# A change to a kernel

A Trainium2 kernel in raw Bass. Each change is traced through the code before it is run; then its result is given, and at the end why.

## The inputs

The reference program's inputs, by name, type and shape:

~~~text
L0_attn_x: float32 [2, 512, 256]
L0_attn_Wqkv: float32 [768, 256]
L0_attn_bqkv: float32 [768]
L0_attn_Wout: float32 [256, 256]
L0_attn_bout: float32 [256]
L0_ffn_router_w: float32 [8, 256]
L0_ffn_w_gate_up: float32 [8, 256, 1024]
L0_ffn_w_down: float32 [8, 512, 256]
L0_ffn_shared_gate_up: float32 [256, 1024]
L0_ffn_shared_down: float32 [512, 256]
~~~

## The kernel

This version passes the check below. Parts that the changes do not touch are left out, as marked.

~~~python
from contextlib import ExitStack
import concourse.bass as bass
from concourse import mybir
ALU = mybir.AluOpType
ACT = mybir.ActivationFunctionType
AX = mybir.AxisListType
F32 = mybir.dt.float32
F32R = mybir.dt.float32r
BF16 = mybir.dt.bfloat16
U32 = mybir.dt.uint32
PE_ENGINE = mybir.EngineType.PE
P = 128
# ... lines 13 to 31 stand in the diff
    NT = NB * S // P
    TB = S // P
    KC = D // P
    E, _, F2 = w_gate_up.shape
    F = F2 // 2
    FC = F // P
    SLOTS = NT + E - 1
    NG = 4
# ... lines 40 to 42 left out
    with ctx:
        def sem(name):
            return ctx.enter_context(nc.semaphore(name))
        BASE = 16512
        KB = 1024
        def at(name, shape, dt, offset):
            return nc.alloc_sbuf_tensor_at(name, shape, dt, offset=BASE + offset)
        x_sb = at("x_sb", [P, NT, D], F32, 0)
# ... lines 51 to 57 stand in the diff
        sgu_raw = at("sgu_raw", [P, KC, F2], F32, 32 * KB)
        sgu_lo = at("sgu_lo", [P, KC, F2], F32R, 32 * KB)
        sdn_raw = at("sdn_raw", [P, FC, D], F32, 40 * KB)
        sdn_lo = at("sdn_lo", [P, FC, D], F32R, 40 * KB)
# ... lines 62 to 68 left out
        v_sb = at("v_sb", [P, NT, H, 32], F32, 96 * KB)
        pT = at("pT", [P, 5, 1024], F32, 112 * KB)
        oT_sb = at("oT_sb", [P, 2, S], F32, 132 * KB)
        ysh_sb = at("ysh_sb", [P, NT, D], F32, 96 * KB)
# ... lines 73 to 99 left out
        ident = little("ident", [P, P], F32, 4)
# ... lines 101 to 118 left out
        lt_b = little("lt_b", [P, P], BF16, 2)
        ones_b = little("ones_b", [P, P], BF16, 2)
        logits = little("logits", [P, NT, E], F32, 4)
        top = little("top", [P, NT], F32, 4)
        hit = little("hit", [P, NT, E], F32, 4)
        onehot = little("onehot", [P, NT, E], F32, 4)
        onehot_b = little("onehot_b", [P, NT, E], BF16, 2)
        first = little("first", [P, NT], F32, 4)
        gate = little("gate", [P, NT], F32, 4)
# ... lines 128 to 137 left out
        pos_u = little("pos_u", [P, NT], U32, 4)
# ... lines 139 to 142 left out
        ps = ctx.enter_context(nc.psum_tensor("ps", [P, 8, 512], F32))
        st_ps = [ps[:, 2 * i:2 * i + 2, :] for i in range(2)]
        m_ps = [ps[:, 4 + i, :] for i in range(2)]
        o_ps = ps[:, 6, :]
        t_ps = ps[:, 7, :]
        xs_dram = nc.dram_tensor("xs_dram", (SLOTS * P, D), F32).ap()
        y_dram = nc.dram_tensor("y_dram", (SLOTS * P, D), F32).ap()
# ... lines 150 to 152 left out
        bo_loaded = sem("bo_loaded")
        wgu_loaded = sem("wgu_loaded")
# ... lines 155 to 162 left out
        var_ready = sem("var_ready")
        rstd_ready = sem("rstd_ready")
        norm_ready = sem("norm_ready")
# ... lines 166 to 169 left out
        m_reduced = sem("m_reduced")
        mT_filled = sem("mT_filled")
        mT_act = sem("mT_act")
        mT_dve = sem("mT_dve")
        max_placed = sem("max_placed")
        st_filled = sem("st_filled")
        exp_done = sem("exp_done")
        causal_done = sem("causal_done")
        pv_done = sem("pv_done")
        oT_copied = sem("oT_copied")
        o_filled = sem("o_filled")
        o_normed = sem("o_normed")
        sh_hi = sem("sh_hi")
        sh_lo = sem("sh_lo")
        post_filled = sem("post_filled")
        post_act = sem("post_act")
        post_dve = sem("post_dve")
        hT_hi_ready = sem("hT_hi_ready")
        hT_lo_ready = sem("hT_lo_ready")
        onehot_ready = sem("onehot_ready")
        top_ready = sem("top_ready")
        gate_ready = sem("gate_ready")
# ... lines 192 to 197 left out
        y_gathered = [sem(f"y_gathered{t}") for t in range(NT)]
# ... lines 199 to 201 left out
        for b in range(NB):
            prep_units += [(f"X{b}{kc}", "AD") for kc in range(KC)]
            prep_units += [(f"QK{b}{mt}", "AD") for mt in range(4)]
            prep_units += [(f"V{b}{i}", "D") for i in range(2)]
# ... lines 206 to 223 stand in the diff
                post_units += [(f"g{s + 1}", "A")]
            post_units += [(f"ht{s}", "D")]
            if s + 2 < SLOTS:
                post_units += [(f"xt{s + 2}", "A")]
# ... lines 228 to 235 stand in the diff
                    ([0, 2], 1), ([1, 3], 1), ([0, 2, 1, 3], 0)]
        def st_plan(u):
# ... lines 238 to 242 left out
        def pt_place(j, kt):
            for u in range(5):
                for j2, kt2, i, c in st_plan(u):
                    if (j2, kt2) == (j, kt):
                        return u, 512 * i + c
# ... lines 248 to 252 left out
        def _(sp):
# ... lines 254 to 256 left out
            sp.wait_ge(zero_ready, 1)
            sp.dma_start(xs_dram.rearrange("(s p) d -> p s d", p=P),
                         zero_sb[:, :].unsqueeze(1).to_broadcast([P, SLOTS, D])).then_inc(slots_zeroed, 16)
            sp.wait_ge(prep_filled, len(prep_units))
            sp.wait_ge(prep_dve, prep.emptied("SK17", "D"))
            sp.wait_ge(prep_act, prep.emptied("SK17", "A"))
            sp.wait_ge(slots_zeroed, 16)
            wgu_v = wgu_sb[:, :].rearrange("p (e k n) -> p e k n", e=E, k=KC)
            next_expert = 0
            def load_wgu(n):
                nonlocal next_expert
                for _ in range(n):
                    if next_expert < E:
                        sp.dma_start(wgu_v[:, next_expert, :, :],
                                     w_gate_up[next_expert].rearrange("(k p) n -> p k n", p=P)).then_inc(wgu_loaded, 16)
                        next_expert += 1
            for g in range(GROUPS):
                b, gi = divmod(g, NG)
                sp.wait_ge(mT_act, g + 1)
                sp.wait_ge(mT_dve, g + 1)
                for par in range(2):
                    for row, src in ((48, mT_hi), (49, mT_lo)):
                        r = 64 * par + row
                        dst = q_op[b][r:r + 1, 2 * gi:2 * gi + 2, :].bitcast(F32)
                        sp.dma_start(dst.rearrange("o j (t k) -> o (j t) k", k=P),
                                     src[8 * par:8 * par + 8, :].bitcast(F32)).then_inc(max_placed, 16)
                if g < 3:
                    load_wgu(2)
                if g == 5:
                    sp.wait_ge(st_filled, 5 * NG)
                    sp.dma_start(sgu_raw[:, :, :], shared_gate_up.rearrange("(k p) n -> p k n", p=P)).then_inc(shared_loaded, 16)
                    sp.dma_start(sdn_raw[:, :, :], shared_down.rearrange("(k p) n -> p k n", p=P)).then_inc(shared_loaded, 16)
                    load_wgu(2)
                    sp.dma_start(bo_bc[:, :], row_broadcast(bout, 0, D)).then_inc(bo_loaded, 16)
            sp.wait_ge(st_filled, 5 * GROUPS)
            wdn_v = wdn_sb[:, :].rearrange("p (e k n) -> p e k n", e=E, k=FC)
            for e in range(E):
                sp.dma_start(wdn_v[:, e, :, :], w_down[e].rearrange("(k p) n -> p k n", p=P)).then_inc(wdn_loaded, 16)
            sp.wait_ge(scattered, 16 * NT)
            def load_slots(s):
                if s >= 3:
                    sp.wait_ge(post_filled, post.filled(f"xt{s - 3}"))
                sp.dma_start(xin[:, s % 3, :], xs_dram[s * P:s * P + P, :]).then_inc(xin_loaded[s % 3], 16)
            for s in range(3):
                load_slots(s)
            for s in range(SLOTS):
                if s + 3 < SLOTS:
                    load_slots(s + 3)
                sp.wait_ge(post_act, post.emptied(f"dn{s}", "A"))
                sp.dma_start(y_dram[s * P:s * P + P, :], ysl[:, s % 2, :]).then_inc(y_stored[s % 2], 16)
            for t in range(NT):
                b, i = divmod(t, TB)
                sp.wait_ge(final_ready, t + 1)
                sp.dma_start(out[b, i * P:i * P + P, :], x_sb[:, t, :]).then_inc(out_stored, 16)
            sp.wait_ge(out_stored, 16 * NT)
        @block.gpsimd
        def _(pool):
            steps = 0
            def step(ins):
                nonlocal steps
                steps += 1
                ins.then_inc(pool_step, 1)
# ... lines 319 to 321 left out
            pool.wait_ge(pool_step, steps)
            step(pool.affine_select(out=ident[:, :], in_=ident[:, :], compare_op=ALU.not_equal, fill=1.0,
# ... lines 324 to 333 stand in the diff
            step(pool.memset(k_rows[:, :], 1.0))
            step(pool.memset(v_sb[:, :, :, 16:32], 1.0))
# ... lines 336 to 349 left out
            for r in (48, 49):
                pool.wait_ge(pool_step, steps)
                step(pool.affine_select(out=k_ones[:, :], in_=k_ones[:, :], compare_op=ALU.not_equal, fill=1.0,
# ... lines 353 to 359 stand in the diff
                    view = pT[:, u, :].rearrange("p (i c) -> p i c", i=2)[:, :, 0:P]
                    pattern = [[0, 2], [1, P]]
                elif u < 4:
                    view = pT[:, u, :].rearrange("p (i c) -> p i c", i=2)[:, :, 0:2 * P]
# ... lines 364 to 369 left out
            def shared_lo(n):
                for c in n:
# ... lines 372 to 377 left out
                    pool.tensor_tensor(o, r, h.bitcast(F32), ALU.subtract).then_inc(sh_lo, 1)
            for g in range(GROUPS):
                for u in range(5):
# ... lines 381 to 388 stand in the diff
            step(pool.memset(ones_b[:, :], 1.0))
# ... lines 390 to 392 left out
            step(pool.iota(slot_no[:, :], [[1, 16]], base=0, channel_multiplier=0, allow_small_or_imprecise_dtypes=True))
# ... lines 394 to 416 stand in the diff
            act.dma_start(wout_raw[:, :, :], Wout.rearrange("(r p) d -> p r d", p=P)).then_inc(w_loaded, 16)
# ... lines 418 to 420 left out
            def prep_unit(name, out_ap, in_ap, **kw):
                act.wait_ge(prep_filled, prep.filled(name))
# ... lines 423 to 427 left out
            act.wait_ge(prep_filled, prep.filled("RW"))
# ... lines 429 to 431 left out
            for b in range(NB):
# ... lines 433 to 437 left out
                for p in range(8):
                    if p % 2 == 0:
                        prep_unit(f"SQ{b}{p}", q_op[b][:, p, :], ps[:, prep.bank(f"SQ{b}{p}"), :])
                    prep_unit(f"SK{b}{p}", k_op[b][0][:, p, :], ps[:, prep.bank(f"SK{b}{p}"), :],
                              bias=k_ones[:, 0:1], scale=k_rows[:, 0:1])
            def exps(g, u):
# ... lines 444 to 454 stand in the diff
            def max_hi(g):
                act.wait_ge(mT_filled, g + 1)
                if g >= 1:
                    act.wait_ge(max_placed, 64 * g)
                act.activation(mT_hi[:, :], t_ps[0:16, 0:P], ACT.Copy, scale=-1.0).then_inc(mT_act, 1)
            def shared_hi(cs):
                for c in cs:
                    act.wait_ge(shared_loaded, 32)
                    if c < 4:
                        k, half = divmod(c, 2)
                        o, r = (w[:, k, 512 * half:512 * half + 512] for w in (sgu_hi, sgu_raw))
# ... lines 466 to 493 stand in the diff
                act.wait_ge(post_dve, post.emptied(f"U{b}{ft}", "D"))
# ... lines 495 to 518 stand in the diff
                post_unit(f"xt{s}", xinT[:, s % 2, :, :].rearrange("p k t -> p (k t)"),
                          ps[:, post.bank(f"xt{s}"), 0:KC * P])
            def slot_silu(s):
                if s >= 2:
                    act.wait_ge(post_dve, post.emptied(f"u{s - 2}", "D"))
                else:
                    act.wait_ge(post_dve, post.emptied(f"U1{FC - 2 + s}", "D"))
# ... lines 526 to 538 left out
        def _(dve):
            steps = 0
            def step(ins):
                nonlocal steps
                steps += 1
                return ins.then_inc(dve_step, 1)
            def settle():
                dve.wait_ge(dve_step, steps)
            norms = 0
# ... lines 548 to 613 left out
            def maxima(g, banks):
                for i in banks:
                    heads, qt = m_plan()[i]
                    n = M_BANKS * g + i
                    w = P * (qt + 1)
                    dve.wait_ge(m_filled, n + 1)
                    if g >= 2:
                        dve.wait_ge(mT_filled, g - 1)
                    c = 4 * MT_ORDER[heads[0]] + qt
                    dve.tensor_reduce(rmax[:, g % 2, c:c + 4 * (len(heads) - 1) + 1:4],
                                      m_ps[n % 2][:, 0:w * len(heads)].rearrange("p (h c) -> p h c", c=w),
                                      AX.X, ALU.max).then_inc(m_reduced, 1)
            def max_lo(g):
                dve.wait_ge(mT_act, g + 1)
                dve.scalar_tensor_tensor(out=mT_lo[:, :], in0=t_ps[0:16, 0:P], scalar=-1.0,
                                         in1=mT_hi[:, :].bitcast(F32), op0=ALU.mult, op1=ALU.subtract) \
                    .then_inc(mT_dve, 1)
            def normalise(g):
                b, gi = divmod(g, NG)
                dve.wait_ge(o_filled, g + 1)
                blocks = t_ps.rearrange("p (q j c) -> p q j c", q=TB, j=4)
                settle()
                step(dve.reciprocal(orec[:, :].rearrange("p (q j) -> p q j", j=4), blocks[:, :, :, HD]))
                settle()
                dst = tok_sb[:, TB * b:TB * b + TB, 64 * gi:64 * gi + 64].rearrange("p q (j d) -> p q j d", d=HD)
# ... lines 639 to 660 stand in the diff
                    dve.wait_ge(post_filled, post.filled(name))
                    dve.tensor_tensor(tok_sb[:, t:t + 2, :], ps[:, post.bank(name), :].rearrange("p (t d) -> p t d", t=2),
# ... lines 663 to 670 stand in the diff
                for t in batch_tiles(b):
# ... lines 672 to 680 stand in the diff
                dve.wait_ge(post_act, post.emptied(f"G{b}{ft}", "A"))
                if ft >= 2 or b:
                    dve.wait_ge(hT_hi_ready, FC * b + ft - 1)
                    dve.wait_ge(hT_lo_ready, FC * b + ft - 1)
                dve.tensor_tensor(h_sb[:, ft % 2, :], ps[:, post.bank(name), :], silu_sb[:, ft % 2, :], ALU.mult) \
                    .then_inc(post_dve, 1)
            def shared_hidden_lo(b, ft):
                dve.wait_ge(hT_hi_ready, FC * b + ft + 1)
                dve.tensor_tensor(hT_lo[:, ft, :], h_sb[:, ft % 2, :], hT_hi[:, ft, :].bitcast(F32), ALU.subtract) \
                    .then_inc(hT_lo_ready, 1)
            def routing():
                e_bc = [P, NT, E]
                dve.wait_ge(post_dve, post.emptied("R1", "D"))
                dve.wait_ge(rconsts_ready, 1)
                dve.tensor_reduce(top[:, :], logits[:, :, :], AX.X, ALU.max).then_inc(top_ready, 1)
                dve.wait_ge(top_ready, 1)
                step(dve.tensor_tensor(hit[:, :, :], logits[:, :, :], top[:, :].unsqueeze(2).to_broadcast(e_bc), ALU.is_equal))
                settle()
                step(dve.tensor_tensor(hit[:, :, :], hit[:, :, :], desc[:, :].unsqueeze(1).to_broadcast(e_bc), ALU.mult))
                settle()
                step(dve.tensor_reduce(first[:, :], hit[:, :, :], AX.X, ALU.max))
                settle()
                step(dve.tensor_tensor(onehot[:, :, :], hit[:, :, :], first[:, :].unsqueeze(2).to_broadcast(e_bc), ALU.is_equal))
                settle()
                dve.tensor_copy(onehot_b[:, :, :], onehot[:, :, :]).then_inc(onehot_ready, 1)
            def slots():
                dve.wait_ge(post_filled, post.filled("RK"))
                bank = ps[:, post.bank("RK"), :]
                ranks = bank[:, 0:NT * E].rearrange("p (t e) -> p t e", e=E)
# ... lines 710 to 726 left out
                dve.tensor_copy(pos_u[:, :], pos_f[:, :]).then_inc(pos_ready, 1)
# ... lines 728 to 731 left out
                settle()
                dve.tensor_scalar(own_u[:, :], own_f[:, :], float(E - 1), None, ALU.min).then_inc(owner_ready, 1)
                dve.wait_ge(gate_ready, 1)
# ... lines 735 to 758 stand in the diff
                dve.wait_ge(post_act, post.emptied(f"g{s}", "A"))
                if s >= 2:
                    dve.wait_ge(post_filled, post.filled(f"ht{s - 2}"))
                else:
                    dve.wait_ge(hT_lo_ready, NB * FC)
                dve.tensor_tensor(h_sb[:, s % 2, :], ps[:, post.bank(name), :], silu_sb[:, s % 2, :], ALU.mult) \
                    .then_inc(post_dve, 1)
            slot_mul(0)
            for s in range(SLOTS):
                name = f"ht{s}"
                dve.wait_ge(post_filled, post.filled(name))
                if s >= 2:
                    dve.wait_ge(post_filled, post.filled(f"dn{s - 2}"))
                dve.tensor_copy(rhT[:, s % 2, :, :].rearrange("p k t -> p (k t)"), ps[:, post.bank(name), :]) \
# ... lines 773 to 787 stand in the diff
                for t in (2 * i, 2 * i + 1):
                    dve.tensor_tensor(x_sb[:, t, :], x_sb[:, t, :], ysh_sb[:, t, :], ALU.add).then_inc(final_ready, 1)
        @block.tensor
        def _(pe):
            def mm(o, lhsT, rhs, start, stop):
                return pe.matmul(o, lhsT, rhs, start=start, stop=stop)
# ... lines 794 to 825 left out
            def hl(hi, lo, *index):
                return hi[index], lo[index]
            every = slice(None)
            for b in range(NB):
                toks = slice(S * b, S * b + S)
# ... lines 831 to 856 left out
            def m_scores(g, banks):
                b, gi = divmod(g, NG)
                for i in banks:
                    heads, qt = m_plan()[i]
                    n = M_BANKS * g + i
                    if n >= 2:
                        pe.wait_ge(m_reduced, n - 1)
                    w = P * (qt + 1)
                    for k, j in enumerate(heads):
                        pair = 2 * gi + j // 2
                        mm(m_ps[n % 2][:, w * k:w * k + w], q_op[b][:, pair, qt * P:qt * P + P],
                           k_op[b][j % 2][:, pair, 0:w], k == 0, False)
                    for k in range(len(heads)):
                        last = mm(m_ps[n % 2][:, w * k + w - P:w * k + w], ident_b[:, :], mask2[:, 0, :],
                                  False, k == len(heads) - 1)
# ... lines 872 to 879 stand in the diff
                n = 5 * g + u
                if u == 0:
                    pe.wait_ge(max_placed, 64 * (g + 1))
                if n >= 2:
                    pe.wait_ge(exp_done, n - 1)
                opened = set()
                plan = st_plan(u)
                for k, (j, kt, i, c) in enumerate(plan):
                    pair = 2 * gi + j // 2
                    w = S - kt * P
                    closes = all(i2 != i for _, _, i2, _ in plan[k + 1:])
                    last = mm(st_ps[n % 2][:, i, c:c + w], k_op[b][j % 2][:, pair, kt * P:kt * P + P],
# ... lines 892 to 913 stand in the diff
                    last = pe.transpose(t_ps[:, P * qt:P * qt + P], oT_sb[:, g % 2, P * qt:P * qt + P], ident[:, :])
# ... lines 915 to 949 stand in the diff
                    for engine, s in (("A", post_act), ("D", post_dve)):
# ... lines 951 to 964 stand in the diff
                    for n in range(2):
                        t = TB * b + 2 * i + n
                        last = split_mm(bank[:, D * n:D * n + D],
# ... lines 968 to 981 stand in the diff
                    t = TB * b + i
                    last = split_mm(bank[:, E * i:E * i + E],
# ... lines 984 to 1005 stand in the diff
                    for n in range(2):
                        c = P * (2 * i + n)
                        last = split_mm(bank[:, D * n:D * n + D],
# ... lines 1009 to 1014 stand in the diff
            def owner(s):
                return nc.values_load(own_u[0:1, s:s + 1], engines=(PE_ENGINE,), min_val=0, max_val=E - 1,
                                      skip_runtime_bounds_check_because="own_u is clamped to 0..E-1 when it is written")
            def slot_xT(s):
# ... lines 1019 to 1022 left out
                last.then_inc(post_filled, 1)
# ... lines 1024 to 1077 left out
~~~

## The check

Each version is built for the chip and then run in the instruction-level simulator with its race detector on. The run must end, and the outputs must be finite and agree with the reference within bounds. A version can fail by a data race, a semaphore race, a deadlock, NaN or inf, wrong values, a read of memory that it has not written, or a refusal by the build. The simulator fills memory that was never written with NaN and refuses most reads of bytes that still belong to an earlier tile. The race detector takes semaphore waits and drains, with what follows from them, as order. Queue order serves between TensorE's matmuls and transposes, except in the row-tile case below; on another engine it does not order a compute instruction's write after an earlier compute instruction's read, whatever the distance. It also counts as data races, when nothing orders them, two engines on one PSUM bank and 32-partition quadrant, reads included; two matmuls from different row tiles of one tiling mode into one bank and quadrant; and two Pool instructions in which different Q7 cores both read or both write the same 16 partitions, the cores being counted from each operand's start partition. A wait on an engine's compute instruction covers its earlier compute instructions. Most reads of SBUF or PSUM bytes last written under another tensor's name are refused, padding included.

## Change 1, to the kernel above

~~~diff
--- before.py
+++ after.py
@@ -13,19 +13,21 @@
 NEG = -1e30
 EPS = 1e-5
 class Banks:
-    def __init__(self, units):
+    def __init__(self, units, n_first=0, first=()):
         self.names = [n for n, _ in units]
         self.index = {n: i for i, n in enumerate(self.names)}
         self.who = dict(units)
+        self.banks = [first[i % len(first)] if i < n_first else i % 8 for i in range(len(units))]
     def bank(self, name):
-        return self.index[name] % 8
+        return self.banks[self.index[name]]
     def filled(self, name):
         return self.index[name] + 1
     def emptied(self, name, engine):
         return sum(engine in self.who[n] for n in self.names[: self.index[name] + 1])
     def before(self, name):
-        i = self.index[name] - 8
-        return self.names[i] if i >= 0 else None
+        i = self.index[name]
+        same = [j for j in range(i) if self.banks[j] == self.banks[i]]
+        return self.names[same[-1]] if same else None
 def build_block(nc, x, Wqkv, bqkv, Wout, bout, router_w, w_gate_up, w_down, shared_gate_up, shared_down, out):
     NB, S, D = x.shape
     H, HD = 16, 16
@@ -51,7 +53,6 @@
         tok_sb = at("tok_sb", [P, NT, D], F32, 8 * KB)
         tT_hi = at("tT_hi", [P, KC, NT * P], F32R, 16 * KB)
         tT_lo = at("tT_lo", [P, KC, NT * P], F32R, 24 * KB)
-        yg_sb = at("yg_sb", [P, NT, D], F32, 16 * KB)
         q_op = [at(f"q_op{b}", [P, 8, S], F32R, (32 + 32 * b) * KB) for b in range(NB)]
         k_op = [[at(f"k_even{b}", [P, 8, S], F32R, (48 + 32 * b) * KB),
                  at(f"k_odd{b}", [P, 8, S], F32R, (188, 16)[b] * KB)] for b in range(NB)]
@@ -206,18 +207,19 @@
             for p in range(8):
                 prep_units += [(f"SQ{b}{p}", "D" if p % 2 else "A"), (f"SK{b}{p}", "AD")]
         prep = Banks(prep_units)
-        post_units = []
-        for b in range(NB):
-            post_units += [(f"A{b}{kc}", "AD") for kc in range(KC)]
-            post_units += [(f"OP{b}{i}", "D") for i in range(2)]
-        for b in range(NB):
-            post_units += [(f"X{b}{kc}", "AD") for kc in range(KC)]
-            post_units += [(f"R{b}", "D")]
-            if b == 1:
-                post_units += [("RK", "D")]
-            for ft in range(FC):
-                post_units += [(f"G{b}{ft}", "A"), (f"U{b}{ft}", "D")]
-            post_units += [(f"DN{b}{i}", "A") for i in range(2)]
+        def attn_out_units(b):
+            return [(f"A{b}{kc}", "AD") for kc in range(KC)] + [(f"OP{b}{i}", "D") for i in range(2)]
+        def router_units(b):
+            return [(f"X{b}{kc}", "AD") for kc in range(KC)] + [(f"R{b}", "D")]
+        def hidden_units(b, fts):
+            return [(f"{n}{b}{ft}", who) for ft in fts for n, who in (("G", "A"), ("U", "D"))]
+        def down_units(b):
+            return [(f"DN{b}{i}", "A") for i in range(2)]
+        post_units = attn_out_units(0) + router_units(0)
+        n_early = len(post_units)
+        post_units += hidden_units(0, [0]) + attn_out_units(1)[:2] + hidden_units(0, [1]) + attn_out_units(1)[2:]
+        post_units += hidden_units(0, [2, 3]) + down_units(0) + router_units(1)
+        post_units += hidden_units(1, [0]) + [("RK", "D")] + hidden_units(1, [1, 2, 3]) + down_units(1)
         post_units += [("xt0", "A"), ("g0", "A"), ("u0", "D"), ("xt1", "A")]
         for s in range(SLOTS):
             if s + 1 < SLOTS:
@@ -228,8 +230,9 @@
             if s + 1 < SLOTS:
                 post_units += [(f"u{s + 1}", "D")]
             post_units += [(f"dn{s}", "A")]
-        post = Banks(post_units)
+        post = Banks(post_units, n_early, (4, 5))
         GROUPS = NB * NG
+        LAG = 3
         M_BANKS = 11
         def m_plan():
             return [([0], 3), ([1], 3), ([2], 3), ([3], 3), ([0], 2), ([1], 2), ([2], 2), ([3], 2),
@@ -324,10 +327,13 @@
                                     base=0, pattern=[[-1, P]], channel_multiplier=1))
             pool.wait_ge(pool_step, steps)
             pool.memset(k_ones[:, :], 0.0).then_inc(consts_ready, 1)
-            def rstd_of(n, tiles):
-                pool.wait_ge(var_ready, n + 1)
+            norms = 0
+            def rstd_of(tiles):
+                nonlocal norms
+                norms += 1
+                pool.wait_ge(var_ready, norms)
                 pool.tensor_tensor(rstd[:, tiles], var_e[:, tiles], mhalf[:, tiles], ALU.pow).then_inc(rstd_ready, 1)
-            rstd_of(0, slice(0, TB))
+            rstd_of(slice(0, TB))
             step(pool.memset(sel[:, :, :, :].bitcast(F32), 0.0))
             step(pool.memset(mask2[:, :, :], 0.0))
             step(pool.memset(ident_b[:, :], 0.0))
@@ -353,7 +359,7 @@
                                         base=-r, pattern=[[-64, 2]], channel_multiplier=1))
             pool.wait_ge(pool_step, steps)
             pool.memset(rmax[:, :, :], 0.0).then_inc(consts_ready, 1)
-            rstd_of(1, slice(TB, 2 * TB))
+            rstd_of(slice(TB, 2 * TB))
             def causal(g, u):
                 pool.wait_ge(exp_done, 5 * g + u + 1)
                 if u < 2:
@@ -381,8 +387,10 @@
                     causal(g, u)
                 if g == 5:
                     shared_lo([0, 1])
+                    rstd_of(slice(0, TB))
                 if g == 6:
                     shared_lo([2, 3])
+                    rstd_of(slice(0, TB))
             shared_lo([4, 5])
             pool.wait_ge(o_filled, GROUPS)
             step(pool.memset(lt_b[:, :], 1.0))
@@ -394,23 +402,22 @@
             pool.wait_ge(pool_step, steps)
             pool.affine_select(out=lt_b[:, :], in_=lt_b[:, :], compare_op=ALU.is_gt, fill=0.0, base=0,
                                pattern=[[1, P]], channel_multiplier=-1).then_inc(rconsts_ready, 1)
-            for n in range(2, 2 + 2 * NB):
-                b = (n - 2) % NB
-                rstd_of(n, slice(TB * b, TB * b + TB))
+            rstd_of(slice(TB, 2 * TB))
+            rstd_of(slice(TB, 2 * TB))
             pool.wait_ge(slots_zeroed, 16)
             pool.wait_ge(pos_ready, 1)
             for t in range(NT):
                 pool.wait_ge(gated_ready, t + 1)
                 pool.indirect_dma_start(xs_dram, bass.IndirectOffsetOnAxis(pos_u[:, t:t + 1], 0),
                                         tok_sb[:, t, :], None).then_inc(scattered, 16)
+            pool.wait_ge(post_act, post.emptied("DN11", "A"))
             pool.wait_ge(y_stored[0], 16 * ((SLOTS + 1) // 2))
             pool.wait_ge(y_stored[1], 16 * (SLOTS // 2))
             for t in range(NT):
-                pool.indirect_dma_start(yg_sb[:, t, :], None, y_dram,
-                                        bass.IndirectOffsetOnAxis(pos_u[:, t:t + 1], 0)).then_inc(y_gathered[t], 16)
-            for n in range(2 + 2 * NB, 2 + 2 * NB + NT // 2):
-                t = 2 * (n - 2 - 2 * NB)
-                rstd_of(n, slice(t, t + 2))
+                pool.indirect_dma_start(ysh_sb[:, t, :], None, y_dram, bass.IndirectOffsetOnAxis(pos_u[:, t:t + 1], 0),
+                                        compute_op=ALU.add).then_inc(y_gathered[t], 16)
+            for t in range(0, NT, 2):
+                rstd_of(slice(t, t + 2))
         @block.scalar
         def _(act):
             act.dma_start(wqkv_raw[:, :, :], Wqkv.rearrange("(r p) d -> p r d", p=P)).then_inc(w_loaded, 16)
@@ -444,11 +451,11 @@
                 n = 5 * g + u
                 act.wait_ge(st_filled, n + 1)
                 if g >= 1:
-                    act.wait_ge(pv_done, 3 * (g - 1) + (1, 1, 2, 2, 3)[u])
+                    act.wait_ge(pv_done, 4 * (g - 1) + (1, 1, 3, 3, 4)[u])
                 act.activation(pT[:, u, :], st_ps[n % 2].rearrange("p i c -> p (i c)"), ACT.Exp, scale=SCALE) \
                     .then_inc(exp_done, 1)
             def oT_copy(g):
-                act.wait_ge(pv_done, 3 * g + 3)
+                act.wait_ge(pv_done, 4 * g + 4)
                 if g >= 2:
                     act.wait_ge(o_filled, g - 1)
                 act.activation(oT_sb[:, g % 2, :], o_ps, ACT.Copy).then_inc(oT_copied, 1)
@@ -466,28 +473,31 @@
                     else:
                         o, r = (w[:, 2 * (c - 4):2 * (c - 4) + 2, :] for w in (sdn_hi, sdn_raw))
                     act.activation(o, r, ACT.Copy).then_inc(sh_hi, 1)
-            for s in range(GROUPS + 3):
-                if 0 <= s - 2 < GROUPS:
-                    exps(s - 2, 0)
-                if 0 <= s - 3 < GROUPS:
-                    oT_copy(s - 3)
-                if 0 <= s - 1 < GROUPS:
-                    max_hi(s - 1)
-                if 0 <= s - 2 < GROUPS:
-                    for u in range(1, 5):
-                        exps(s - 2, u)
-                if s == 7:
-                    shared_hi([0, 1])
-                if s == 8:
-                    shared_hi([2, 3])
-                if s == 9:
-                    shared_hi([4, 5])
             def post_unit(name, out_ap, in_ap, func=ACT.Copy):
                 act.wait_ge(post_filled, post.filled(name))
                 return act.activation(out_ap, in_ap, func).then_inc(post_act, 1)
-            for b in range(NB):
+            def transposed_hi(b, name):
                 for kc in range(KC):
-                    post_unit(f"A{b}{kc}", tT_hi[:, kc, S * b:S * b + S], ps[:, post.bank(f"A{b}{kc}"), :])
+                    post_unit(f"{name}{b}{kc}", tT_hi[:, kc, S * b:S * b + S], ps[:, post.bank(f"{name}{b}{kc}"), :])
+            for s in range(GROUPS + LAG + 1):
+                e = s - LAG
+                if 0 <= e < GROUPS:
+                    exps(e, 0)
+                if 0 <= e - 1 < GROUPS:
+                    oT_copy(e - 1)
+                if 0 <= s - 1 < GROUPS:
+                    max_hi(s - 1)
+                if 0 <= e < GROUPS:
+                    for u in range(1, 5):
+                        exps(e, u)
+                if s == GROUPS:
+                    transposed_hi(0, "A")
+                    shared_hi([0, 1])
+                if s == GROUPS + 1:
+                    shared_hi([2, 3])
+                if s == GROUPS + 2:
+                    shared_hi([4, 5])
+                    transposed_hi(0, "X")
             def shared_hidden(b, ft):
                 post_unit(f"G{b}{ft}", silu_sb[:, ft % 2, :], ps[:, post.bank(f"G{b}{ft}"), :], ACT.Silu)
             def shared_hidden_hi(b, ft):
@@ -495,24 +505,30 @@
                 if b == 1:
                     act.wait_ge(post_filled, post.filled("DN01"))
                 act.activation(hT_hi[:, ft, :], h_sb[:, ft % 2, :], ACT.Copy).then_inc(hT_hi_ready, 1)
-            for b in range(NB):
-                for kc in range(KC):
-                    post_unit(f"X{b}{kc}", tT_hi[:, kc, S * b:S * b + S], ps[:, post.bank(f"X{b}{kc}"), :])
-                if b == 1:
-                    act.wait_ge(top_ready, 1)
-                    act.activation(gate[:, :], top[:, :], ACT.Sigmoid).then_inc(gate_ready, 1)
-                for ft in range(FC):
+            def shared_units(b, fts):
+                for ft in fts:
                     if b or ft >= 2:
                         bb, ff = (b, ft - 2) if ft >= 2 else (b - 1, ft + 2)
                         act.wait_ge(post_dve, post.emptied(f"U{bb}{ff}", "D"))
                     shared_hidden(b, ft)
                     if ft >= 1:
                         shared_hidden_hi(b, ft - 1)
-                shared_hidden_hi(b, FC - 1)
+                    if ft == FC - 1:
+                        shared_hidden_hi(b, ft)
+            def shared_down(b):
                 for i in range(2):
                     name = f"DN{b}{i}"
                     post_unit(name, ysh_sb[:, TB * b + 2 * i:TB * b + 2 * i + 2, :].rearrange("p t d -> p (t d)"),
                               ps[:, post.bank(name), :])
+            shared_units(0, [0])
+            transposed_hi(1, "A")
+            shared_units(0, [1, 2, 3])
+            shared_down(0)
+            transposed_hi(1, "X")
+            act.wait_ge(top_ready, 1)
+            act.activation(gate[:, :], top[:, :], ACT.Sigmoid).then_inc(gate_ready, 1)
+            shared_units(1, [0, 1, 2, 3])
+            shared_down(1)
             def slot_xT(s):
                 if s >= 2:
                     act.wait_ge(post_filled, post.filled(f"u{s - 2}"))
@@ -639,22 +655,14 @@
                 dve.tensor_tensor(dst, blocks[:, :, :, 0:HD],
                                   orec[:, :].rearrange("p (q j) -> p q j", j=4).unsqueeze(3).to_broadcast([P, TB, 4, HD]),
                                   ALU.mult).then_inc(o_normed, 1)
-            for s in range(GROUPS + 3):
-                if 0 <= s - 1 < GROUPS:
-                    max_lo(s - 1)
-                if s < GROUPS:
-                    maxima(s, range(0, 9))
-                if 0 <= s - 3 < GROUPS:
-                    normalise(s - 3)
-                if s < GROUPS:
-                    maxima(s, range(9, M_BANKS))
-            dve.wait_ge(bo_loaded, 16)
-            for b in range(NB):
+            def transposed_lo(b, name):
                 for kc in range(KC):
-                    name = f"A{b}{kc}"
-                    dve.wait_ge(post_act, post.emptied(name, "A"))
-                    dve.tensor_tensor(tT_lo[:, kc, S * b:S * b + S], ps[:, post.bank(name), :],
+                    unit = f"{name}{b}{kc}"
+                    dve.wait_ge(post_act, post.emptied(unit, "A"))
+                    dve.tensor_tensor(tT_lo[:, kc, S * b:S * b + S], ps[:, post.bank(unit), :],
                                       tT_hi[:, kc, S * b:S * b + S].bitcast(F32), ALU.subtract).then_inc(post_dve, 1)
+            def projected(b):
+                dve.wait_ge(bo_loaded, 16)
                 for i in range(2):
                     name = f"OP{b}{i}"
                     t = TB * b + 2 * i
@@ -663,8 +671,8 @@
                                       bo_bc[:, :].unsqueeze(1).to_broadcast([P, 2, D]), ALU.add).then_inc(post_dve, 1)
                 dve.wait_ge(post_dve, post.emptied(f"OP{b}1", "D"))
                 norm_stats(tok_sb, batch_tiles(b))
-            for b in range(NB):
-                dve.wait_ge(rstd_ready, NB + b + 1)
+            def residual(b):
+                dve.wait_ge(rstd_ready, norms)
                 for t in batch_tiles(b):
                     step(norm_apply(tok_sb, tok_sb, t))
                 settle()
@@ -672,9 +680,34 @@
                     step(dve.tensor_tensor(x_sb[:, t, :], x_sb[:, t, :], tok_sb[:, t, :], ALU.add))
                 settle()
                 norm_stats(x_sb, batch_tiles(b))
-                dve.wait_ge(rstd_ready, 2 * NB + b + 1)
+            def second_norm(b):
+                dve.wait_ge(rstd_ready, norms)
                 for t in batch_tiles(b):
                     norm_apply(tok_sb, x_sb, t).then_inc(norm_ready, 1)
+            def take_logits(b):
+                name = f"R{b}"
+                dve.wait_ge(post_filled, post.filled(name))
+                dve.tensor_copy(logits[:, TB * b:TB * b + TB, :].rearrange("p t e -> p (t e)"),
+                                ps[:, post.bank(name), 0:TB * E]).then_inc(post_dve, 1)
+            for s in range(GROUPS + LAG + 1):
+                if s < GROUPS:
+                    maxima(s, range(0, 3))
+                if 0 <= s - 1 < GROUPS:
+                    max_lo(s - 1)
+                if s < GROUPS:
+                    maxima(s, range(3, 9))
+                if 0 <= s - LAG - 1 < GROUPS:
+                    normalise(s - LAG - 1)
+                if s < GROUPS:
+                    maxima(s, range(9, M_BANKS))
+                if s == GROUPS:
+                    transposed_lo(0, "A")
+                    projected(0)
+                if s == GROUPS + 1:
+                    residual(0)
+                if s == GROUPS + 2:
+                    second_norm(0)
+                    transposed_lo(0, "X")
             def shared_hidden(b, ft):
                 name = f"U{b}{ft}"
                 dve.wait_ge(post_filled, post.filled(name))
@@ -735,24 +768,28 @@
                 for t in range(NT):
                     dve.tensor_scalar(tok_sb[:, t, :], tok_sb[:, t, :], gate[:, t:t + 1], None, ALU.mult) \
                         .then_inc(gated_ready, 1)
-            for b in range(NB):
-                for kc in range(KC):
-                    name = f"X{b}{kc}"
-                    dve.wait_ge(post_act, post.emptied(name, "A"))
-                    dve.tensor_tensor(tT_lo[:, kc, S * b:S * b + S], ps[:, post.bank(name), :],
-                                      tT_hi[:, kc, S * b:S * b + S].bitcast(F32), ALU.subtract).then_inc(post_dve, 1)
-                name = f"R{b}"
-                dve.wait_ge(post_filled, post.filled(name))
-                dve.tensor_copy(logits[:, TB * b:TB * b + TB, :].rearrange("p t e -> p (t e)"),
-                                ps[:, post.bank(name), 0:TB * E]).then_inc(post_dve, 1)
-                if b == 1:
-                    routing()
-                    slots()
-                for ft in range(FC):
+            def shared_units(b, fts):
+                for ft in fts:
                     shared_hidden(b, ft)
                     if ft >= 1:
                         shared_hidden_lo(b, ft - 1)
-                shared_hidden_lo(b, FC - 1)
+                    if ft == FC - 1:
+                        shared_hidden_lo(b, ft)
+            take_logits(0)
+            shared_units(0, [0])
+            transposed_lo(1, "A")
+            shared_units(0, [1])
+            projected(1)
+            shared_units(0, [2])
+            residual(1)
+            shared_units(0, [3])
+            second_norm(1)
+            transposed_lo(1, "X")
+            take_logits(1)
+            routing()
+            shared_units(1, [0])
+            slots()
+            shared_units(1, [1, 2, 3])
             def slot_mul(s):
                 name = f"u{s}"
                 dve.wait_ge(post_filled, post.filled(name))
@@ -773,15 +810,12 @@
                     .then_inc(post_dve, 1)
                 if s + 1 < SLOTS:
                     slot_mul(s + 1)
-            dve.wait_ge(post_act, post.emptied("DN11", "A"))
             for i in range(NT // 2):
                 for t in (2 * i, 2 * i + 1):
                     dve.wait_ge(y_gathered[t], 16)
-                    step(dve.tensor_tensor(ysh_sb[:, t, :], ysh_sb[:, t, :], yg_sb[:, t, :], ALU.add))
-                settle()
                 norm_stats(ysh_sb, [2 * i, 2 * i + 1])
             for i in range(NT // 2):
-                dve.wait_ge(rstd_ready, 3 * NB + i + 1)
+                dve.wait_ge(rstd_ready, norms - NT // 2 + i + 1)
                 for t in (2 * i, 2 * i + 1):
                     step(norm_apply(ysh_sb, ysh_sb, t))
                 settle()
@@ -872,8 +906,8 @@
                     last.then_inc(m_filled, 1)
             def max_transpose(g):
                 pe.wait_ge(m_reduced, M_BANKS * (g + 1))
-                if g >= 3:
-                    pe.wait_ge(o_normed, g - 2)
+                if g >= LAG + 1:
+                    pe.wait_ge(o_normed, g - LAG)
                 pe.transpose(t_ps[0:16, 0:P], rmax[:, g % 2, :], ident[:, :]).then_inc(mT_filled, 1)
             def st_scores(g, u):
                 b, gi = divmod(g, NG)
@@ -892,22 +926,20 @@
                               q_op[b][:, pair, kt * P:S], i not in opened, closes)
                     opened.add(i)
                 last.then_inc(st_filled, 1)
-            def pv(g, kts, units):
+            def pv(g, kt, units):
                 b, gi = divmod(g, NG)
                 pe.wait_ge(causal_done, 5 * g + units)
-                if kts[0] == 0 and g >= 1:
+                if kt == 0 and g >= 1:
                     pe.wait_ge(oT_copied, g)
-                for kt in kts:
-                    for j in range(4):
-                        u, c = pt_place(j, kt)
-                        w = S - kt * P
-                        last = pe.matmul(o_ps[32 * j:32 * j + 32, kt * P:S], v_sb[:, TB * b + kt, 4 * gi + j, :],
-                                         pT[:, u, c:c + w], start=kt == 0, stop=kt == 2,
-                                         tile_position=(0, 32 * j))
+                for j in range(4):
+                    u, c = pt_place(j, kt)
+                    w = S - kt * P
+                    last = pe.matmul(o_ps[32 * j:32 * j + 32, kt * P:S], v_sb[:, TB * b + kt, 4 * gi + j, :],
+                                     pT[:, u, c:c + w], start=kt == 0, stop=kt == 2, tile_position=(0, 32 * j))
                 last.then_inc(pv_done, 1)
             def o_transposes(g):
                 pe.wait_ge(oT_copied, g + 1)
-                pe.wait_ge(mT_dve, min(g + 3, GROUPS))
+                pe.wait_ge(mT_dve, min(g + LAG + 1, GROUPS))
                 if g >= 1:
                     pe.wait_ge(o_normed, g)
                 for qt in range(TB):
@@ -915,35 +947,6 @@
                 last.then_inc(o_filled, 1)
             pe.wait_ge(prep_dve, prep.emptied("SK17", "D"))
             pe.wait_ge(prep_act, prep.emptied("SK17", "A"))
-            for s in range(GROUPS + 3):
-                e, m = s - 2, s
-                on_e, on_m = 0 <= e < GROUPS, m < GROUPS
-                if on_e:
-                    st_scores(e, 0)
-                if 0 <= s - 3 < GROUPS:
-                    pv(s - 3, (2,), 5)
-                if 0 <= s - 1 < GROUPS:
-                    max_transpose(s - 1)
-                if on_m:
-                    m_scores(m, range(0, 3))
-                if on_e:
-                    st_scores(e, 1)
-                if on_m:
-                    m_scores(m, range(3, 6))
-                if on_e:
-                    pv(e, (0,), 2)
-                    st_scores(e, 2)
-                if on_m:
-                    m_scores(m, range(6, 9))
-                if 0 <= s - 3 < GROUPS:
-                    o_transposes(s - 3)
-                if on_e:
-                    st_scores(e, 3)
-                if on_m:
-                    m_scores(m, range(9, M_BANKS))
-                if on_e:
-                    st_scores(e, 4)
-                    pv(e, (1, 3), 4)
             def enter_post(name):
                 prev = post.before(name)
                 if prev:
@@ -951,14 +954,13 @@
                         if engine in post.who[prev]:
                             pe.wait_ge(s, post.emptied(prev, engine))
                 return ps[:, post.bank(name), :]
-            pe.wait_ge(o_normed, GROUPS)
-            pe.wait_ge(exp_done, 5 * GROUPS)
-            for b in range(NB):
+            def transposed(b, name):
                 for kc in range(KC):
-                    bank = enter_post(f"A{b}{kc}")
+                    bank = enter_post(f"{name}{b}{kc}")
                     for i in range(TB):
                         last = pe.transpose(bank[:, P * i:P * i + P], tok_sb[:, TB * b + i, kc * P:kc * P + P], ident[:, :])
                     last.then_inc(post_filled, 1)
+            def out_projection(b):
                 for i in range(2):
                     bank = enter_post(f"OP{b}{i}")
                     pe.wait_ge(post_dve, post.emptied(f"A{b}1", "D"))
@@ -968,14 +970,7 @@
                                         [(hl(tT_hi, tT_lo, every, kc, slice(t * P, t * P + P)),
                                           hl(woT_hi, woT_lo, every, kc, every)) for kc in range(KC)])
                     last.then_inc(post_filled, 1)
-            for b in range(NB):
-                toks = slice(S * b, S * b + S)
-                pe.wait_ge(norm_ready, TB * NB + TB * (b + 1))
-                for kc in range(KC):
-                    bank = enter_post(f"X{b}{kc}")
-                    for i in range(TB):
-                        last = pe.transpose(bank[:, P * i:P * i + P], tok_sb[:, TB * b + i, kc * P:kc * P + P], ident[:, :])
-                    last.then_inc(post_filled, 1)
+            def router(b):
                 bank = enter_post(f"R{b}")
                 pe.wait_ge(post_dve, post.emptied(f"X{b}1", "D"))
                 for i in range(TB):
@@ -984,22 +979,69 @@
                                     [(hl(tT_hi, tT_lo, every, kc, slice(t * P, t * P + P)),
                                       hl(rwT_hi, rwT_lo, every, kc, every)) for kc in range(KC)])
                 last.then_inc(post_filled, 1)
-                if b == 1:
-                    bank = enter_post("RK")
-                    pe.wait_ge(onehot_ready, 1)
-                    oh = onehot_b[:, :, :].rearrange("p t e -> p (t e)")
-                    mm(bank[:, 0:NT * E], lt_b[:, :], oh, True, False)
-                    for k in range(1, NT):
-                        mm(bank[:, E * k:NT * E], ones_b[:, :], oh[:, 0:(NT - k) * E], False, False)
-                    for k in range(NT):
-                        last = mm(bank[:, NT * E:NT * E + E], ones_b[:, :], oh[:, E * k:E * k + E], False, k == NT - 1)
-                    last.then_inc(post_filled, 1)
-                pe.wait_ge(sh_lo, 6)
-                for ft in range(FC):
+            for s in range(GROUPS + LAG + 1):
+                e, m = s - LAG, s
+                on_e, on_m = 0 <= e < GROUPS, m < GROUPS
+                if on_e:
+                    st_scores(e, 0)
+                if on_m:
+                    m_scores(m, (0, 1))
+                if 0 <= e - 1 < GROUPS:
+                    pv(e - 1, 2, 5)
+                if 0 <= s - 1 < GROUPS:
+                    max_transpose(s - 1)
+                if on_m:
+                    m_scores(m, (2,))
+                if on_e:
+                    st_scores(e, 1)
+                if on_m:
+                    m_scores(m, (3, 4))
+                if on_e:
+                    st_scores(e, 2)
+                    pv(e, 0, 2)
+                if on_m:
+                    m_scores(m, (5, 6))
+                if on_e:
+                    st_scores(e, 3)
+                if on_m:
+                    m_scores(m, (7,))
+                if 0 <= e - 1 < GROUPS:
+                    o_transposes(e - 1)
+                if on_m:
+                    m_scores(m, (8,))
+                if on_e:
+                    st_scores(e, 4)
+                if on_m:
+                    m_scores(m, (9, 10))
+                if on_e:
+                    pv(e, 1, 4)
+                    pv(e, 3, 4)
+                if s == GROUPS:
+                    pe.wait_ge(m_reduced, M_BANKS * GROUPS)
+                    transposed(0, "A")
+                    out_projection(0)
+                if s == GROUPS + 2:
+                    pe.wait_ge(norm_ready, TB * NB + TB)
+                    transposed(0, "X")
+                    router(0)
+            def ranks():
+                bank = enter_post("RK")
+                pe.wait_ge(onehot_ready, 1)
+                oh = onehot_b[:, :, :].rearrange("p t e -> p (t e)")
+                mm(bank[:, 0:NT * E], lt_b[:, :], oh, True, False)
+                for k in range(1, NT):
+                    mm(bank[:, E * k:NT * E], ones_b[:, :], oh[:, 0:(NT - k) * E], False, False)
+                for k in range(NT):
+                    last = mm(bank[:, NT * E:NT * E + E], ones_b[:, :], oh[:, E * k:E * k + E], False, k == NT - 1)
+                last.then_inc(post_filled, 1)
+            def hidden(b, fts):
+                for ft in fts:
                     for name, c in ((f"G{b}{ft}", ft * P), (f"U{b}{ft}", F + ft * P)):
                         bank = enter_post(name)
                         split_mm(bank, [(hl(sgu_hi, sgu_lo, every, kc, slice(c, c + P)),
-                                         hl(tT_hi, tT_lo, every, kc, toks)) for kc in range(KC)]).then_inc(post_filled, 1)
+                                         hl(tT_hi, tT_lo, every, kc, slice(S * b, S * b + S)))
+                                        for kc in range(KC)]).then_inc(post_filled, 1)
+            def down(b):
                 for i in range(2):
                     bank = enter_post(f"DN{b}{i}")
                     pe.wait_ge(hT_lo_ready, FC * (b + 1))
@@ -1009,6 +1051,22 @@
                                         [(hl(hT_hi, hT_lo, every, ft, slice(c, c + P)),
                                           hl(sdn_hi, sdn_lo, every, ft, every)) for ft in range(FC)])
                     last.then_inc(post_filled, 1)
+            pe.wait_ge(exp_done, 5 * GROUPS)
+            pe.wait_ge(sh_lo, 6)
+            hidden(0, [0])
+            pe.wait_ge(o_normed, GROUPS)
+            transposed(1, "A")
+            hidden(0, [1])
+            out_projection(1)
+            hidden(0, [2, 3])
+            down(0)
+            pe.wait_ge(norm_ready, 2 * TB * NB)
+            transposed(1, "X")
+            router(1)
+            hidden(1, [0])
+            ranks()
+            hidden(1, [1, 2, 3])
+            down(1)
             pe.wait_ge(owner_ready, 1)
             pe.wait_ge(wgu_loaded, 16 * E)
             pe.wait_ge(wdn_loaded, 16 * E)
~~~

### Trace

1. The hunks in order.
 - `Banks` takes `n_first` and `first`, giving an explicit bank list; `before` searches the same bank.
 - `yg_sb` goes.
 - `post_units` are reordered; the early ones take banks 4 and 5; `LAG = 3`.
 - Pool: `rstd_of` counts its own calls; two calls move inside the group loop (g 5 and 6); the gather becomes an accumulating one into `ysh_sb`.
 - ACT: `pv_done` goes to 4 per group; `A0`, `X0` and shared work move into steps 8 to 10; units are reordered.
 - DVE: `transposed_lo`, `projected`, `residual`, `second_norm` for batch 0 move into steps 8 to 10; the final add goes.
 - PE: `pv` takes one kt; the loop is rewritten; `transposed(0, "A")` and `out_projection(0)` run at s = 8, X0 and the router at s = 10; `hidden(0, [0])` stands before the `o_normed` wait.

2. Sizes. `q_op0` at 32 KB, `k_even0` at 48 KB, each `[P, 8, S]` F32R, fit with S = 512: 8·512·4 = 16 KB. H·HD = 256 = D, so KC = 2. NB = 2, TB = 4, NT = 8, GROUPS = 8. The loops run s = 0..11.

3. Banks. `attn_out_units(0)` is A00, A01, OP00, OP01; `router_units(0)` is X00, X01, R0; n_early = 7. They take banks 4,5,4,5,4,5,4, which are `m_ps`. At s = 8 PE waits `m_reduced` 88, so all maxima have been read. `before("A00")` is None, and that wait supplies the order. From index 7: G00 bank 7, U00 bank 0, A10 bank 1, A11 bank 2, G01 bank 3, U01 bank 4.

4. Does the longer lag deadlock the middle of the loop? Take s = 6, e = 3. `max_transpose(5)` needs `o_normed` 2; `normalise(1)` ran at DVE s = 5, giving 2. `o_transposes(2)` needs `mT_dve` min(6, 8) = 6; `max_lo(5)` is at DVE s = 6 behind maxima 0..2, whose scores PE issues as (0, 1) and (2). Before `max_hi(5)` ACT has `oT_copy(2)`, which waits `pv_done` 12, met by `pv(2, 2, 5)` issued before `max_transpose(5)`. No cycle.

5. `pv_done`. The order per group is kt 0, 1, 3, 2: counts 1, 2, 3, 4. Exps u = 2, 3 wait for 3, u = 4 for 4. These match the `causal_done` units 2, 4, 4, 5 that `pv` takes. Closed by `(1, 1, 3, 3, 4)[u]`.

6. Norm counts at s = 8. PE issues the A0 transposes after `o_transposes(4)`, which waited `o_normed` 4; groups 0..3 fill batch 0 of `tok_sb`. DVE `projected(0)` makes stats; Pool `rstd_of` follows `causal(5, 4)`; `residual(0)` is at DVE s = 9. The second `rstd_of` follows `causal(6, 4)`, and PE asks for `norm_ready` 16 + 4 = 20 at s = 10. No loop of waits appears here.

7. Where do the moved transposes land? `transposed_hi(0, "A")` at ACT s = 8 writes `tT_hi[:, kc, 0:512]`, base 16 KB, kc stride 4 KB: 16..18 KB and 20..22 KB. `transposed_lo(0, "A")` on DVE writes `tT_lo` at 24 KB: 24..26 KB and 28..30 KB. Who else holds 16..32 KB? `at(f"k_odd{b}", [P, 8, S], F32R, (188, 16)[b] * KB)`: `k_odd1` occupies 16..32 KB, 2 KB a pair, pair p at 16 + 2p.

8. Is `k_odd1` dead at s = 8? PE runs e = s − 3: g = 5 at s = 8, g = 6 at s = 9, g = 7 at s = 10. `st_scores` takes `k_op[b][j % 2][:, pair, kt * P:kt * P + P]` with pair = 2·gi + j//2. For g = 6, gi = 2: j = 1 reads pair 4 at 24..26 KB. For g = 7, j = 1 reads pair 6 at 28..30 KB. These are exactly the two `tT_lo` slices. `tT_hi` covers pairs 0 and 2, needed by groups 4 and 5, already issued.

9. Is there an order that puts the g = 6 reads first? PE's s = 8 ends with `out_projection(0)`, containing `pe.wait_ge(post_dve, post.emptied(f"A{b}1", "D"))`. That waits for both `tT_lo` writes. Only then does s = 9 issue `st_scores(6, 0)`. So the writes precede the reads on every schedule, and nothing refills `k_odd1`, since its SK units belong to prep. The old code had these transposes after the whole group loop, behind `pe.wait_ge(exp_done, 5 * GROUPS)`.

10. Might a race be reported for these bytes first? Earlier `k_odd1` reads (`m_scores` to s = 7, `st_scores(5, ...)` at s = 8) stand before A00's transposes on PE; ACT waits `post_filled` and DVE waits ACT. The Trainium skill's TensorE page has matmuls completing in program order, and a wait on the increment covers them. The writes are ordered after these reads, and before the g = 6 reads. So this is no race: `st_scores(6, ...)` reads bytes last written as `tT_lo` under the name `k_odd1`, a refused read. The kt loop covers j = 1 in some unit of g = 6 at s = 9.

11. A second place: G00 writes bank 7, which is `t_ps`. At s = 11 PE issues `o_transposes(7)`, then waits only for `exp_done` 40 and `sh_lo` 6, neither of which depends on `normalise(7)`. `enter_post("G00")` has no predecessor in bank 7. `pe.wait_ge(o_normed, GROUPS)` follows `hidden(0, [0])`. DVE may still be reading `t_ps`: a bank conflict, as the Trainium skill's PSUM page describes for a TensorE write against a VectorE read. It comes two steps after the g = 6 reads.

12. The tail. The accumulate gather is issued from Pool, the queue the skill's DMA page requires for accumulate; it waits for DN11 on ACT, and each t names its own `ysh_sb` row once. DVE waits `y_gathered[t]` before the stats. Nothing fails there.

13. Weighing. The overwritten `k_odd1` is certain and met at s = 9. The bank 7 conflict is unordered too, but arises at s = 11. Had the simulator let the stale read pass, the scores of groups 6 and 7 would be wrong. The forecast is a refused read of bytes that now belong to `tT_lo`, with a data race as the runner-up.

Verdict before the run: it reads memory that it has not written, or goes out of bounds (chance of passing: 3 in 100).

### Result

The version read memory that it had not written, or went out of bounds.

~~~text
RuntimeError: Attempt to read data for sbuf tensor k_odd1_58 (id: 15) accessed memory that's potentially conflicting with
  - tT_lo_52 (line 51, 
~~~

## Trying a fix

Steps 7 to 10 found it: at s = 9 `st_scores(6, ...)` reads `k_odd1` at 24 to 26 KB, last written as `tT_lo`. The message, cut after "line 51,", names both tensors. Batch 0 needs 8 KB outside pairs 4 to 7; step 11's bank 7 overlap needs mending too.

~~~diff
--- before.py
+++ after.py
@@ -54,4 +54,6 @@
         tT_hi = at("tT_hi", [P, KC, NT * P], F32R, 16 * KB)
         tT_lo = at("tT_lo", [P, KC, NT * P], F32R, 24 * KB)
+        postT_hi = [at(f"postT_hi{b}", [P, KC, S], F32R, (16 + 8 * b) * KB) for b in range(NB)]
+        postT_lo = [at(f"postT_lo{b}", [P, KC, S], F32R, (20 + 8 * b) * KB) for b in range(NB)]
         q_op = [at(f"q_op{b}", [P, 8, S], F32R, (32 + 32 * b) * KB) for b in range(NB)]
         k_op = [[at(f"k_even{b}", [P, 8, S], F32R, (48 + 32 * b) * KB),
@@ -217,5 +219,5 @@
             return [(f"DN{b}{i}", "A") for i in range(2)]
         post_units = attn_out_units(0) + router_units(0)
-        n_early = len(post_units)
+        n_early = len(post_units) + 1
         post_units += hidden_units(0, [0]) + attn_out_units(1)[:2] + hidden_units(0, [1]) + attn_out_units(1)[2:]
         post_units += hidden_units(0, [2, 3]) + down_units(0) + router_units(1)
@@ -479,5 +481,5 @@
             def transposed_hi(b, name):
                 for kc in range(KC):
-                    post_unit(f"{name}{b}{kc}", tT_hi[:, kc, S * b:S * b + S], ps[:, post.bank(f"{name}{b}{kc}"), :])
+                    post_unit(f"{name}{b}{kc}", postT_hi[b][:, kc, :], ps[:, post.bank(f"{name}{b}{kc}"), :])
             for s in range(GROUPS + LAG + 1):
                 e = s - LAG
@@ -660,6 +662,6 @@
                     unit = f"{name}{b}{kc}"
                     dve.wait_ge(post_act, post.emptied(unit, "A"))
-                    dve.tensor_tensor(tT_lo[:, kc, S * b:S * b + S], ps[:, post.bank(unit), :],
-                                      tT_hi[:, kc, S * b:S * b + S].bitcast(F32), ALU.subtract).then_inc(post_dve, 1)
+                    dve.tensor_tensor(postT_lo[b][:, kc, :], ps[:, post.bank(unit), :],
+                                      postT_hi[b][:, kc, :].bitcast(F32), ALU.subtract).then_inc(post_dve, 1)
             def projected(b):
                 dve.wait_ge(bo_loaded, 16)
@@ -968,5 +970,5 @@
                         t = TB * b + 2 * i + n
                         last = split_mm(bank[:, D * n:D * n + D],
-                                        [(hl(tT_hi, tT_lo, every, kc, slice(t * P, t * P + P)),
+                                        [(hl(postT_hi[b], postT_lo[b], every, kc, slice(t % TB * P, t % TB * P + P)),
                                           hl(woT_hi, woT_lo, every, kc, every)) for kc in range(KC)])
                     last.then_inc(post_filled, 1)
@@ -977,5 +979,5 @@
                     t = TB * b + i
                     last = split_mm(bank[:, E * i:E * i + E],
-                                    [(hl(tT_hi, tT_lo, every, kc, slice(t * P, t * P + P)),
+                                    [(hl(postT_hi[b], postT_lo[b], every, kc, slice(t % TB * P, t % TB * P + P)),
                                       hl(rwT_hi, rwT_lo, every, kc, every)) for kc in range(KC)])
                 last.then_inc(post_filled, 1)
@@ -1040,5 +1042,5 @@
                         bank = enter_post(name)
                         split_mm(bank, [(hl(sgu_hi, sgu_lo, every, kc, slice(c, c + P)),
-                                         hl(tT_hi, tT_lo, every, kc, slice(S * b, S * b + S)))
+                                         hl(postT_hi[b], postT_lo[b], every, kc, every))
                                         for kc in range(KC)]).then_inc(post_filled, 1)
             def down(b):
~~~

Batch 0 now occupies 16 to 24 KB, whose `k_odd1` pairs groups 4 and 5 have finished reading; batch 1 starts at 24 KB after `exp_done` 40. With `n_early` 8, G00 moves to bank 5 behind X01, so `normalise(7)` keeps bank 7 alone. No space is added. The risk is another early overlap in left-out allocations, or a fault in the accumulating gather that the stopped run never reached. Chance of passing: 73 in 100.

The patched version passed the check.

The passing run confirms that batch 0 of the transposed data fits at 16 to 24 KB and that nothing which the first refusal hid now fails; no chip ran it. This cures the overwrite, with every move of the change kept. The bank 5 hunk is not proven by itself: no run showed a bank 7 race. It makes G00 wait until X01 is emptied, and still leaves `hidden(0, [0])` ahead of the `o_normed` wait.

## Why change 1 failed

The check sets the rule: most reads of SBUF or PSUM bytes last written under another tensor's name are refused. Before the change, `pe.wait_ge(o_normed, GROUPS)` and `pe.wait_ge(exp_done, 5 * GROUPS)` stood ahead of every post transposition, so all groups had read `k_odd1` before its bytes were reused.

By the code a chip would be harmed too: transposed token data would serve as keys (not run).

The trace in hindsight. Steps 7 to 9 decided it: the address overlap, the pairs still to be read, and the `post_dve` wait that fixes the order.

Step 6 is false in "PE asks for `norm_ready` 16 + 4 = 20": `TB * NB + TB` is 8 + 4 = 12. Its conclusion stands. In step 1, "the final add goes" holds only for the add of `yg_sb` into `ysh_sb`: the last add of `ysh_sb` into `x_sb` stays.

The runs do not settle step 11, which the code supports: G00 has index 7, bank 7 is `t_ps`, and PE waits there for `exp_done` and `sh_lo` without waiting for `normalise(7)`. The first run stopped before it, and the patched version no longer has it: with `n_early` 8, G00 takes `first[7 % 2]`, bank 5. OP10, at index 13, is the next unit there and finds G00 through `before`.

The accumulating gather of step 12 lies behind the first stop as well. The passing run bears that step out.

To carry over. When work is moved ahead of the end of a loop, compare the byte ranges it writes, slice by slice, with every tensor placed at the same addresses that later trips read before it is written anew, or that an earlier trip may still be reading.
